# A change to a kernel

A Trainium2 kernel in raw Bass. Each change is traced through the code before it is run; then its result is given, and at the end why.

## The inputs

The reference program's inputs, by name, type and shape:

~~~text
x: float32 [32, 128, 128]
cond_1024: float32 [32, 128]
L0_cond_weight: float32 [128, 128]
L1_cond_conv_b: float32 [128]
L1_cond_Wp: float32 [128, 128]
L1_cond_bp: float32 [128]
L1_cond_Ws: float32 [128, 64]
L1_cond_bs: float32 [64]
L1_cond_A_log: float32 [64]
L1_cond_dt_log: float32 [64]
L1_cond_Wo: float32 [64, 128]
L1_cond_bo: float32 [128]
L2_cond_W: float32 [128, 256]
L2_cond_b: float32 [128]
L2_cond_alpha: float32 [128]
L3_cond_Wxz: float32 [128, 128]
L3_cond_bxz: float32 [128]
L3_cond_Whz: float32 [128, 128]
L3_cond_bhz: float32 [128]
L3_cond_Wxr: float32 [128, 128]
L3_cond_bxr: float32 [128]
L3_cond_Whr: float32 [128, 128]
L3_cond_bhr: float32 [128]
L3_cond_Wxh: float32 [128, 128]
L3_cond_bxh: float32 [128]
L3_cond_Whh: float32 [128, 128]
L3_cond_bhh: float32 [128]
L3_cond_Whq: float32 [128, 128]
L3_cond_bhq: float32 [128]
~~~

## The kernel

This version passes the check below. Parts that the changes do not touch are left out, as marked.

~~~python
import concourse.bass as bass
from concourse import mybir
from contextlib import ExitStack
BATCH = 32
TIME = 128
CH = 128
N_STATE = 64
COLS = TIME * BATCH
STEPS = 4
CHUNK = STEPS * BATCH
CHUNKS = TIME // STEPS
BANK = 512
SLABS = COLS // BANK
BLOCK = 32
WINDOWS = TIME // BLOCK
WCOLS = BLOCK * BATCH
GROUPS = CH // BLOCK
ROWLEN = 2 * BLOCK
HALF_B = BATCH // 2
HALF_T = TIME // 2
FIRST_WEIGHTS = 4
LEAD = 6
EPS = 1e-8
WEIGHTS = ["l0", "ws", "wp_b", "wp_c", "wo", "l2_h", "l2_z",
           "hr", "hz", "hh", "xr", "xz", "xh", "hq"]
VECTORS = ["conv_b", "bp_b", "bp_c", "bs", "bo", "a_log", "dt_log", "l2_b", "alpha",
           "bxr", "bhr", "bxz", "bhz", "bxh", "bhh"]
def build(nc, x, cond, weights, vectors, bhq, out):
    f32 = mybir.dt.float32
    ACT = mybir.ActivationFunctionType
    ALU = mybir.AluOpType
    ctx = ExitStack()
    with ctx:
        def sb(name, shape):
            return ctx.enter_context(nc.sbuf_tensor(name, shape, f32))
        def sem(name):
            return ctx.enter_context(nc.semaphore(name))
        x_nat = sb("x_nat", [128, CHUNKS, CH])
        xT = sb("xT", [CH, COLS])
        xs = sb("xs", [CH, COLS])
# ... lines 41 to 45 left out
        log_in = sb("log_in", [128, TIME * HALF_B + 2])
# ... lines 47 to 60 left out
        condT = sb("condT", [CH, BATCH])
        ysT = sb("ysT", [CH, BATCH])
        ys_sq = sb("ys_sq", [CH, BATCH])
        w0_sq = sb("w0_sq", [CH, CH])
        norm = sb("norm", [CH, 6, BATCH])
        dmod = sb("dmod", [CH, BATCH])
        filt = sb("filt", [CH, ROWLEN])
        filt_end = sb("filt_end", [1, ROWLEN])
        ident = sb("ident", [128, 128])
        flip = sb("flip", [BATCH, BATCH])
        ones = sb("ones", [128, BANK])
        proj_b = sb("proj_b", [128, 2])
        dt_a = sb("dt_a", [128, 2])
        leak = sb("leak", [CH, 1])
        gbias = sb("gbias", [CH, 3])
        dbias = sb("dbias", [CH, 4, CH])
        half = sb("half", [128, 1])
        warm = sb("warm", [128, 1])
        halved = sb("halved", [CH, 2, CH])
        r_sb = sb("r_sb", [CH, BATCH])
        z_sb = sb("z_sb", [CH, BATCH])
# ... lines 82 to 86 left out
        hid = sb("hid", [CH, 2, STEPS, BATCH])
# ... lines 88 to 90 left out
        h2 = sb("h2", [CH, 2, STEPS, BATCH])
        x3 = sb("x3", [CH, 2, CHUNK])
        y_sb = sb("y_sb", [128, 2, CH])
        filt_dram = nc.dram_tensor("filt_dram", [(CH + 1) * ROWLEN], f32, kind="Internal")
        ps = ctx.enter_context(nc.psum_tensor("ps", [128, 8, BANK], f32))
# ... lines 96 to 100 left out
        SMALL = 7
        PROJ_B = 2
        BANK_U = [4, 5, 6, 7]
        BANK_B = [4, 5, 0, 1]
        BANK_C = [6, 7, 2, 3]
        BANK_Y = [(4, 5), (0, 1), (1, 3), (5, 7)]
        def w(name):
            return w_sb[:, WEIGHTS.index(name), :]
        def vec(name):
            k = VECTORS.index(name)
            return v_sb[:, k:k + 1]
        dt = soft[:, TIME * HALF_B + 1:TIME * HALF_B + 2]
        SOFT_AD = slice(TIME * HALF_B, TIME * HALF_B + 2)
        ZERO_DVE = 12
        XS_DVE = 4
        ADD_POOL = 2
        def wait_x1(engine, j):
            if j == 0:
                engine.wait_ge(x1_pool_done, ADD_POOL)
            else:
                engine.wait_ge(x1_done, 2 * (j + 1) - ADD_POOL)
        def win(j):
            return slice(j * BANK, (j + 1) * BANK)
        def bcast(t, n):
            return t[:, :].rearrange("p (o b) -> p o b", o=1).to_broadcast([CH, n, BATCH])
        def tb(t, lo, n):
            return t[:, lo:lo + n].rearrange("p (t b) -> p t b", b=BATCH)
# ... lines 128 to 132 left out
        const_ready = sem("const_ready")
        cond_turned = sem("cond_turned")
        filt_done = sem("filt_done")
        ys_done, sq_done = sem("ys_done"), sem("sq_done")
        norm_mm, norm_in, norm_root, norm_step = (
            sem(n) for n in ("norm_mm", "norm_in", "norm_root", "norm_step"))
        x_turned, xT_done, xs_done, xs_pool_done, l0_mm, l0_scaled, x1_done, x1_pool_done = (
            sem(n) for n in ("x_turned", "xT_done", "xs_done", "xs_pool_done", "l0_mm", "l0_scaled", "x1_done",
                             "x1_pool_done"))
        win_done, conv_mm, conv_done = sem("win_done"), sem("conv_mm"), sem("conv_done")
        pb_mm, pb_done = sem("pb_mm"), sem("pb_done")
        relu_done, abs_done, tanh_done, log_done, soft_done = (
            sem(n) for n in ("relu_done", "abs_done", "tanh_done", "log_done", "soft_done"))
        decay_step, ad_relu, ad_abs, ad_tanh, ad_log = (
            sem(n) for n in ("decay_step", "ad_relu", "ad_abs", "ad_tanh", "ad_log"))
        u_mm, b_mm, c_mm, u_done = sem("u_mm"), sem("b_mm"), sem("c_mm"), sem("u_done")
        c_done = sem("c_done")
        carry_done = sem("carry_done")
        drive_done, scan_done, gated_done, y_mm, x2_done = (
            sem(n) for n in ("drive_done", "scan_done", "gated_done", "y_mm", "x2_done"))
        vec_done = sem("vec_done")
        pre_g, pre_sig, pre_gx, pre_s, pre_h = (
# ... lines 155 to 159 left out
        q_done, zh_done, omz_done, new_done, hid_done, gx_done, s_done = (
            sem(n) for n in ("q_done", "zh_done", "omz_done", "new_done", "hid_done", "gx_done",
                             "s_done"))
# ... lines 163 to 167 left out
        def _(sp_eng):
            sp_eng.dma_start(cond_nat[:, :], cond).then_inc(ld_cond, 16)
            x_v = x.rearrange("b (c s) d -> s b c d", s=STEPS)
            hc = CHUNKS // 2
            def load_x(half):
                for s in range(STEPS):
                    sp_eng.dma_start(x_nat[s * BATCH:(s + 1) * BATCH, half * hc:(half + 1) * hc, :],
                                     x_v[s, :, half * hc:(half + 1) * hc, :]).then_inc(ld_x[half], 16)
            load_x(0)
            sp_eng.wait_ge(filt_done, 2)
            sp_eng.dma_start(filt_dram[0:CH * ROWLEN].rearrange("(d m) -> d m", m=ROWLEN),
                             filt[:, :]).then_inc(st_filt, 16)
            sp_eng.dma_start(filt_dram[CH * ROWLEN:(CH + 1) * ROWLEN].rearrange("(o m) -> o m", o=1),
                             filt_end[:, :]).then_inc(st_filt, 16)
            load_x(1)
            sp_eng.dma_start(w_sb[:, 1:FIRST_WEIGHTS, :],
                             weights[:, 1:FIRST_WEIGHTS, :]).then_inc(ld_w, 16)
            sp_eng.wait_ge(st_filt, 32)
            sp_eng.wait_ge(toep_zero_dve, 1)
            sp_eng.wait_ge(toep_zero_pool, 1)
            for g in range(GROUPS):
                src = bass.AP(filt_dram, g * BLOCK * ROWLEN,
                              [[1, BLOCK], [ROWLEN, BLOCK], [BLOCK, 2], [1, BLOCK]])
                rows = slice(g * BLOCK, (g + 1) * BLOCK)
                sp_eng.dma_start(toep[rows, :, :, rows], src).then_inc(ld_toep, 16)
            sp_eng.dma_start(w_sb[:, FIRST_WEIGHTS:, :],
                             weights[:, FIRST_WEIGHTS:, :]).then_inc(ld_w_rest, 16)
            sp_eng.dma_start(bhq_rows[:, :], bhq.rearrange("(o n) -> o n", o=1)
                             .to_broadcast([128, CH])).then_inc(ld_bhq, 16)
            def send(pair, par, c):
                sp_eng.wait_ge(y_done, c + 1)
                sp_eng.dma_start(out_v[bass.ds(c, 1), :, :, :].rearrange("o s b d -> (o s) b d"),
                                 y_sb[:, par, :]).then_inc(out_sent[par], 16)
            with sp_eng.Fori(0, CHUNKS // 2) as pair:
                send(pair, 0, pair * 2)
                send(pair, 1, pair * 2 + 1)
            for par in range(2):
                sp_eng.wait_ge(out_sent[par], 16 * (CHUNKS // 2 + par))
        @block.gpsimd
        def _(pool):
            nc.gpsimd.memset(ident[:, :], 0.0).then_inc(const_ready, 1)
            nc.gpsimd.memset(flip[:, :], 0.0).then_inc(const_ready, 1)
            pool.wait_ge(const_ready, 2)
            nc.gpsimd.affine_select(out=ident[:, :], in_=ident[:, :], compare_op=ALU.not_equal,
                                    fill=1.0, base=0, pattern=[[-1, 128]],
                                    channel_multiplier=1).then_inc(const_ready, 1)
            nc.gpsimd.affine_select(out=flip[:, :], in_=flip[:, :], compare_op=ALU.not_equal,
                                    fill=1.0, base=1 - BATCH, pattern=[[1, BATCH]],
                                    channel_multiplier=1).then_inc(const_ready, 1)
            nc.gpsimd.memset(ones[:, :], 1.0).then_inc(const_ready, 1)
            nc.gpsimd.memset(filt[:, :], 0.0).then_inc(const_ready, 1)
            nc.gpsimd.memset(filt_end[:, :], 0.0).then_inc(const_ready, 1)
            nc.gpsimd.memset(half[:, :], 0.5).then_inc(const_ready, 1)
            nc.gpsimd.memset(decay_t[:, :, :], 1.0).then_inc(const_ready, 1)
            pool.wait_ge(const_ready, 9)
            nc.gpsimd.memset(decay_t[:, :, 0:1], 0.0).then_inc(const_ready, 1)
            nc.gpsimd.memset(toep[:, ZERO_DVE:, :, :], 0.0).then_inc(toep_zero_pool, 1)
            for q in range(ADD_POOL):
                cols = slice(q * BANK, (q + 1) * BANK)
                pool.wait_ge(l0_scaled, q + 1)
                nc.gpsimd.tensor_tensor(x1[:, cols], x1[:, cols], xT[:, cols],
                                        ALU.add).then_inc(x1_pool_done, 1)
            pool.wait_ge(ys_done, 2)
            for q in range(XS_DVE, SLABS):
                pool.wait_ge(xT_done, q + 1)
                nc.gpsimd.tensor_tensor(tb(xs, q * BANK, BANK), tb(xT, q * BANK, BANK),
                                        bcast(ysT, BANK // BATCH), ALU.mult).then_inc(xs_pool_done, 1)
        @block.scalar
        def _(act):
            act.dma_start(w_sb[:, 0, :], weights[:, 0, :]).then_inc(ld_w0, 16)
            act.dma_start(v_sb[:, :], vectors).then_inc(ld_v, 16)
            act.wait_ge(norm_in, 1)
            nc.scalar.activation(norm[:, 1, :], norm[:, 0, :], ACT.Sqrt).then_inc(norm_root, 1)
            k_log = VECTORS.index("a_log")
            log_pair = v_sb[:, k_log:k_log + 2]
            def decay_parts():
                nc.scalar.activation(soft[:, SOFT_AD], log_pair, ACT.Relu).then_inc(ad_relu, 1)
                nc.scalar.activation(log_in[:, SOFT_AD], log_pair, ACT.Abs).then_inc(ad_abs, 1)
                act.wait_ge(ad_abs, 1)
                nc.scalar.activation(log_in[:, SOFT_AD], log_in[:, SOFT_AD], ACT.Tanh,
                                     scale=0.5).then_inc(ad_tanh, 1)
                act.wait_ge(ad_tanh, 1)
                nc.scalar.activation(log_in[:, SOFT_AD], log_in[:, SOFT_AD], ACT.Ln,
                                     scale=0.5, bias=half[:, 0:1]).then_inc(ad_log, 1)
                nc.scalar.activation(warm[:, :], half[:, :], ACT.Tanh)
            def copy_u(j):
                act.wait_ge(u_mm, j + 1)
                nc.scalar.activation(u_sb[:, win(j)], ps[:, BANK_U[j], :], ACT.Identity,
                                     bias=vec("bs")).then_inc(u_done, 1)
            act.wait_ge(const_ready, 8)
            act.wait_ge(ld_v, 16)
            for q in range(SLABS):
                act.wait_ge(x_turned, q + 1)
                nc.scalar.activation(xT[:, q * BANK:(q + 1) * BANK], ps[:, q % 2, :],
                                     ACT.Copy).then_inc(xT_done, 1)
                if q == SLABS // 2 + 2:
                    copy_u(0)
            for j in range(1, WINDOWS):
                copy_u(j)
            decay_parts()
            def absolute(j):
                act.wait_ge(b_mm, j + 1)
                nc.scalar.activation(log_in[:, win(j)], ps[:, BANK_B[j], :], ACT.Abs,
                                     bias=proj_b[:, 0:1]).then_inc(abs_done, 1)
            def tanh_b(j):
                act.wait_ge(abs_done, j + 1)
                nc.scalar.activation(log_in[:, win(j)], log_in[:, win(j)], ACT.Tanh,
                                     scale=0.5).then_inc(tanh_done, 1)
            def log_b(j):
                act.wait_ge(tanh_done, j + 1)
                nc.scalar.activation(log_in[:, win(j)], log_in[:, win(j)], ACT.Ln,
                                     scale=0.5, bias=half[:, 0:1]).then_inc(log_done, 1)
            def tanh_c(j):
                act.wait_ge(c_mm, j + 1)
                nc.scalar.activation(gate_c[:, j * BLOCK:(j + 1) * BLOCK, :], ps[:, BANK_C[j], :]
                                     .rearrange("p (t b) -> p t b", b=HALF_B), ACT.Tanh,
                                     bias=proj_b[:, 1:2]).then_inc(c_done, 1)
            def lead_step(t):
                act.wait_ge(pre_g, t + 1)
                nc.scalar.activation(g_sb[:, :], ps_g[:, (t % STEPS) * BATCH:(t % STEPS + 1) * BATCH],
                                     ACT.Tanh, scale=0.5).then_inc(pre_sig, 1)
                act.wait_ge(pre_s, t + 1)
                nc.scalar.activation(h2[:, t // STEPS % 2, t % STEPS, :], s_sb[:, :],
                                     ACT.Tanh, scale=0.5).then_inc(pre_h, 1)
            act.wait_ge(pb_done, 2)
            for h in range(2):
                for j in (2 * h, 2 * h + 1):
                    absolute(j)
                    tanh_b(j)
                if h == 1:
                    tanh_c(2)
                    tanh_c(3)
                log_b(2 * h)
                log_b(2 * h + 1)
                if h == 0:
                    tanh_c(0)
                    tanh_c(1)
            for t in range(LEAD):
                lead_step(t)
            def step(n, k8, l2):
                par, k = k8 // STEPS, k8 % STEPS
                here = slice(k * BATCH, (k + 1) * BATCH)
                par2, k2 = (k8 + LEAD) // STEPS % 2, (k8 + LEAD) % STEPS
                act.wait_ge(r_ready, n)
                nc.scalar.activation(r_sb[:, :], ps_r[par][:, here], ACT.Tanh,
                                     scale=0.5).then_inc(r_sig, 1)
                act.wait_ge(z_ready, n)
                nc.scalar.activation(z_sb[:, :], ps_z[par][:, here], ACT.Tanh,
                                     scale=0.5).then_inc(z_sig, 1)
                if l2:
                    act.wait_ge(g_ready, n)
                    nc.scalar.activation(g_sb[:, :], ps_g[:, k2 * BATCH:(k2 + 1) * BATCH],
                                         ACT.Tanh, scale=0.5).then_inc(g_sig, 1)
                act.wait_ge(c_ready, n)
                nc.scalar.activation(cand_sb[:, :], ps_c[par][:, here], ACT.Tanh).then_inc(c_tanh, 1)
                if l2:
                    act.wait_ge(s_done, n)
                    nc.scalar.activation(h2[:, par2, k2, :], s_sb[:, :], ACT.Tanh,
                                         scale=0.5).then_inc(h2_done, 1)
            pairs = CHUNKS // 2
            with act.Fori(0, pairs - 1) as pair:
                for k8 in range(2 * STEPS):
                    step(pair * (2 * STEPS) + (k8 + 1), k8, True)
            for k8 in range(2 * STEPS):
                step((pairs - 1) * 2 * STEPS + k8 + 1, k8, k8 < 2 * STEPS - LEAD)
        @block.vector
        def _(dve):
            nc.vector.memset(toep[:, 0:ZERO_DVE, :, :], 0.0).then_inc(toep_zero_dve, 1)
            dve.wait_ge(cond_turned, 2)
            dve.wait_ge(const_ready, 7)
            nc.vector.tensor_copy(filt[:, BLOCK - 1:2 * BLOCK - 1],
                                  ps[:, SMALL, BATCH:2 * BATCH]).then_inc(filt_done, 2)
            nc.vector.tensor_copy(condT[:, :], ps[:, SMALL, 0:BATCH]).then_inc(ys_done, 1)
            nc.vector.tensor_scalar(ysT[:, :], ps[:, SMALL, 0:BATCH], float(CH) ** -0.5, None,
                                    ALU.mult).then_inc(ys_done, 1)
            dve.wait_ge(ys_done, 2)
            nc.vector.tensor_tensor(ys_sq[:, :], ysT[:, :], ysT[:, :], ALU.mult).then_inc(sq_done, 1)
            dve.wait_ge(ld_w0, 16)
            nc.vector.tensor_tensor(w0_sq[:, :], w("l0"), w("l0"), ALU.mult).then_inc(sq_done, 1)
            dve.wait_ge(norm_mm, 1)
            nc.vector.tensor_scalar(norm[:, 0, :], ps[:, SMALL, 2 * BATCH:3 * BATCH], EPS, None,
# ... lines 349 to 352 left out
            nc.vector.tensor_tensor(norm[:, 3, :], norm[:, 2, :], norm[:, 2, :],
                                    ALU.mult).then_inc(norm_step, 1)
            dve.wait_ge(norm_step, 2)
            nc.vector.tensor_tensor(norm[:, 4, :], norm[:, 3, :], norm[:, 0, :],
                                    ALU.mult).then_inc(norm_step, 1)
            dve.wait_ge(norm_step, 3)
            nc.vector.tensor_scalar(norm[:, 5, :], norm[:, 4, :], -0.5, 1.5, ALU.mult,
                                    ALU.add).then_inc(norm_step, 1)
            dve.wait_ge(norm_step, 4)
            nc.vector.tensor_tensor(dmod[:, :], norm[:, 2, :], norm[:, 5, :],
                                    ALU.mult).then_inc(norm_step, 1)
            dve.wait_ge(norm_step, 5)
            slab_t = BANK // BATCH
            def finish_x1(q):
                lo = q * BANK
                dve.wait_ge(l0_mm, q + 1)
                nc.vector.tensor_tensor(tb(x1, lo, BANK), ps[:, 2 + q % 2, :]
                                        .rearrange("p (t b) -> p t b", b=BATCH),
                                        bcast(dmod, slab_t), ALU.mult).then_inc(l0_scaled, 1)
                dve.wait_ge(l0_scaled, q + 1)
                if q >= ADD_POOL:
                    nc.vector.tensor_tensor(x1[:, lo:lo + BANK], x1[:, lo:lo + BANK],
                                            xT[:, lo:lo + BANK], ALU.add).then_inc(x1_done, 1)
            def window(j):
                wait_x1(dve, j)
                nc.vector.transpose(
                    x1_win[:, :, j, :].rearrange("p d b -> p b d"),
                    tb(x1, j * WCOLS, WCOLS)[:, ::-1, :].rearrange("p t b -> p b t")
                ).then_inc(win_done, 1)
            def scale_x(q):
                dve.wait_ge(xT_done, q + 1)
                nc.vector.tensor_tensor(tb(xs, q * BANK, BANK), tb(xT, q * BANK, BANK),
                                        bcast(ysT, slab_t), ALU.mult).then_inc(xs_done, 1)
            scale_x(0)
            for q in range(SLABS):
# ... lines 388 to 393 left out
                    window(1)
            window(2)
            window(3)
            dve.wait_ge(ld_v, 16)
            dve.wait_ge(pb_mm, 2)
            nc.vector.tensor_tensor(proj_b[:, 0:1], ps[:, PROJ_B, 0:1], vec("bp_b"),
                                    ALU.add).then_inc(pb_done, 1)
            nc.vector.tensor_tensor(proj_b[:, 1:2], ps[:, PROJ_B, 1:2], vec("bp_c"),
                                    ALU.add).then_inc(pb_done, 1)
            dve.wait_ge(const_ready, 10)
            nc.vector.tensor_scalar(leak[:, :], vec("alpha"), -2.0, 2.0, ALU.mult,
                                    ALU.add).then_inc(vec_done, 1)
            for k, gate in enumerate(("r", "z", "h")):
                nc.vector.tensor_tensor(gbias[:, k:k + 1], vec("bx" + gate), vec("bh" + gate),
                                        ALU.add).then_inc(vec_done, 1)
            dve.wait_ge(vec_done, 4)
            for k in range(3):
                nc.vector.tensor_scalar(dbias[:, k, :], ident[:, :], gbias[:, k:k + 1], None,
                                        ALU.mult).then_inc(vec_done, 1)
            nc.vector.tensor_scalar(dbias[:, 3, :], ident[:, :], vec("l2_b"), None,
                                    ALU.mult).then_inc(vec_done, 1)
            def turn_back(j):
                dve.wait_ge(conv_mm, 1)
                src = ps[:, :, :].rearrange("p a (m j b) -> p j b (a m)", j=WINDOWS, b=BATCH)
                nc.vector.transpose(tb(conv, j * WCOLS, WCOLS).rearrange("p t b -> p b t"),
                                    src[:, j, :, :]).then_inc(conv_done, 1)
            def relu_b(j):
                dve.wait_ge(abs_done, j + 1)
                nc.vector.tensor_scalar(soft[:, win(j)], ps[:, BANK_B[j], :], proj_b[:, 0:1], 0.0,
                                        ALU.add, ALU.max).then_inc(relu_done, 1)
            def half_cols(j):
                return slice(j % 2 * BLOCK, (j % 2 + 1) * BLOCK)
            def soft_window(j):
                dve.wait_ge(log_done, j + 1)
                dve.wait_ge(relu_done, j + 1)
                nc.vector.tensor_tensor(soft[:, win(j)], soft[:, win(j)], log_in[:, win(j)],
                                        ALU.subtract).then_inc(soft_done, 1)
            def drive_window(j):
                dve.wait_ge(soft_done, j + 2)
                dve.wait_ge(u_done, j + 1)
                nc.vector.tensor_tensor(
                    drive[:, j // 2, :, half_cols(j)].rearrange("p b t -> p t b"),
                    u_sb[:, win(j)].rearrange("p (t b) -> p t b", b=HALF_B),
                    soft[:, win(j)].rearrange("p (t b) -> p t b", b=HALF_B),
                    ALU.mult).then_inc(drive_done, 1)
            def scan(h):
                dve.wait_ge(drive_done, 2 * (h + 1))
                if h == 1:
                    nc.vector.scalar_tensor_tensor(
                        out=drive[:, 1, :, 0:1], in0=state[:, 0, :, HALF_T - 1:HALF_T],
                        scalar=dt_a[:, 1:2], in1=drive[:, 1, :, 0:1],
                        op0=ALU.mult, op1=ALU.add).then_inc(carry_done, 1)
                    dve.wait_ge(carry_done, 1)
                nc.vector.tensor_tensor_scan(state[:, h, :, :].rearrange("p b t -> p (b t)"),
                                             decay_t[:, :, :].rearrange("p b t -> p (b t)"),
                                             drive[:, h, :, :].rearrange("p b t -> p (b t)"),
                                             0.0, ALU.mult, ALU.add).then_inc(scan_done, 1)
            def gate_window(j):
                dve.wait_ge(c_done, j + 1)
                dve.wait_ge(scan_done, j // 2 + 1)
                nc.vector.scalar_tensor_tensor(
                    out=gated[:, j * BLOCK:(j + 1) * BLOCK, :],
                    in0=state[:, j // 2, :, half_cols(j)].rearrange("p b t -> p t b"),
                    scalar=dt, in1=gate_c[:, j * BLOCK:(j + 1) * BLOCK, :],
                    op0=ALU.mult, op1=ALU.mult).then_inc(gated_done, 1)
            def x2_window(j):
                dve.wait_ge(y_mm, j + 1)
                for hb in range(2):
                    cols = slice(hb * HALF_B, (hb + 1) * HALF_B)
                    nc.vector.scalar_tensor_tensor(
                        out=tb(x2, j * WCOLS, WCOLS)[:, :, cols],
                        in0=ps[:, BANK_Y[j][hb], :].rearrange("p (t b) -> p t b", b=HALF_B),
                        scalar=vec("bo"), in1=tb(x1, j * WCOLS, WCOLS)[:, :, cols],
                        op0=ALU.add, op1=ALU.add).then_inc(x2_done, 1)
            def lead_step(t):
                dve.wait_ge(pre_sig, t + 1)
                nc.vector.scalar_tensor_tensor(
                    out=gx_sb[:, :], in0=g_sb[:, :], scalar=1.0, in1=x2[:, t * BATCH:(t + 1) * BATCH],
                    op0=ALU.add, op1=ALU.mult).then_inc(pre_gx, 1)
                dve.wait_ge(pre_gx, t + 1)
                nc.vector.scalar_tensor_tensor(
                    out=s_sb[:, :], in0=h2[:, (t - 1) // STEPS % 2, (t - 1) % STEPS, :],
                    scalar=leak[:, :], in1=gx_sb[:, :], op0=ALU.mult, op1=ALU.add
                ).then_inc(pre_s, 1)
                if t % STEPS == STEPS - 1:
                    c = t // STEPS
                    dve.wait_ge(pre_h, t + 2)
                    nc.vector.tensor_tensor(x3[:, c % 2, :], x2[:, c * CHUNK:(c + 1) * CHUNK],
                                            h2[:, c % 2, :, :].rearrange("p s b -> p (s b)"),
                                            ALU.add).then_inc(x3_done, 1)
            dve.wait_ge(ld_w_rest, 16)
            for k, name in enumerate(("hr", "hh")):
                nc.vector.tensor_scalar(halved[:, k, :], w(name), 0.5, None,
                                        ALU.mult).then_inc(vec_done, 1)
            dve.wait_ge(ad_log, 1)
            nc.vector.tensor_tensor(soft[:, SOFT_AD], soft[:, SOFT_AD], log_in[:, SOFT_AD],
                                    ALU.subtract).then_inc(soft_done, 1)
            dve.wait_ge(soft_done, 1)
            nc.vector.tensor_tensor(dt_a[:, 0:1], soft[:, SOFT_AD.start:SOFT_AD.start + 1], dt,
                                    ALU.mult).then_inc(decay_step, 1)
            dve.wait_ge(decay_step, 1)
            nc.vector.tensor_scalar(dt_a[:, 1:2], dt_a[:, 0:1], -1.0, 1.0, ALU.mult,
                                    ALU.add).then_inc(decay_step, 1)
            dve.wait_ge(decay_step, 2)
            nc.vector.tensor_scalar(decay_t[:, :, :], decay_t[:, :, :], dt_a[:, 1:2], None,
                                    ALU.mult).then_inc(decay_step, 1)
            dve.wait_ge(pb_done, 2)
            dve.wait_ge(decay_step, 3)
            for j in range(WINDOWS):
                turn_back(j)
            relu_b(0)
            relu_b(1)
            soft_window(0)
            drive_window(0)
            soft_window(1)
            drive_window(1)
            scan(0)
            gate_window(0)
            gate_window(1)
            dve.wait_ge(ys_done, 2)
            nc.vector.tensor_copy(h2[:, 1, STEPS - 1, :], condT[:, :]).then_inc(pre_h, 1)
            nc.vector.tensor_copy(hid[:, 1, STEPS - 1, :], condT[:, :]).then_inc(hid_done, 1)
            relu_b(2)
            relu_b(3)
            x2_window(0)
            soft_window(2)
            x2_window(1)
            dve.wait_ge(pre_h, 1)
            dve.wait_ge(x2_done, 2)
            lead_step(0)
            drive_window(2)
            lead_step(1)
            soft_window(3)
            drive_window(3)
            lead_step(2)
            scan(1)
            lead_step(3)
            gate_window(2)
            gate_window(3)
            lead_step(4)
            x2_window(2)
            lead_step(5)
            x2_window(3)
            dve.wait_ge(x2_done, 2 * WINDOWS)
            dve.wait_ge(ld_bhq, 16)
            nc.vector.memset(y_sb[:, 1, :], 0.0).then_inc(out_sent[1], 16)
            def send_y(c, par, sent):
                if not isinstance(sent, int) or sent > 0:
                    dve.wait_ge(out_sent[par], sent)
                dve.wait_ge(y_ready, c + 1)
                nc.vector.tensor_tensor(y_sb[:, par, :], ps_y, bhq_rows[:, :],
                                        ALU.add).then_inc(y_done, 1)
            def step(n, t_off, k8, l2, out_chunk, out_count):
                par, k = k8 // STEPS, k8 % STEPS
                prev = hid[:, (k8 - 1) // STEPS % 2, (k8 - 1) % STEPS, :]
                t2 = k8 + LEAD
                par2, k2 = t2 // STEPS % 2, t2 % STEPS
                prev2 = h2[:, (t2 - 1) // STEPS % 2, (t2 - 1) % STEPS, :]
                dve.wait_ge(r_sig, n)
                dve.wait_ge(hid_done, n)
                nc.vector.scalar_tensor_tensor(out=q_sb[:, :], in0=r_sb[:, :], scalar=1.0, in1=prev,
                                               op0=ALU.add, op1=ALU.mult).then_inc(q_done, 1)
                dve.wait_ge(z_sig, n)
                nc.vector.scalar_tensor_tensor(out=zh_sb[:, :], in0=z_sb[:, :], scalar=1.0, in1=prev,
                                               op0=ALU.add, op1=ALU.mult).then_inc(zh_done, 1)
                nc.vector.tensor_scalar(omz_sb[:, :], z_sb[:, :], -0.5, 0.5, ALU.mult,
                                        ALU.add).then_inc(omz_done, 1)
                if l2:
                    dve.wait_ge(g_sig, n)
                    col = t_off + (k8 + LEAD) * BATCH
                    nc.vector.scalar_tensor_tensor(
                        out=gx_sb[:, :], in0=g_sb[:, :], scalar=1.0, in1=x2[:, bass.ds(col, BATCH)],
                        op0=ALU.add, op1=ALU.mult).then_inc(gx_done, 1)
                dve.wait_ge(c_tanh, n)
                dve.wait_ge(omz_done, n)
                nc.vector.tensor_tensor(new_sb[:, :], omz_sb[:, :], cand_sb[:, :],
                                        ALU.mult).then_inc(new_done, 1)
                if l2:
                    dve.wait_ge(gx_done, n)
                    nc.vector.scalar_tensor_tensor(out=s_sb[:, :], in0=prev2, scalar=leak[:, :],
                                                   in1=gx_sb[:, :], op0=ALU.mult,
                                                   op1=ALU.add).then_inc(s_done, 1)
                dve.wait_ge(new_done, n)
                nc.vector.scalar_tensor_tensor(out=hid[:, par, k, :], in0=zh_sb[:, :], scalar=0.5,
                                               in1=new_sb[:, :], op0=ALU.mult,
                                               op1=ALU.add).then_inc(hid_done, 1)
                if k == 1 and out_count is not None:
                    send_y(out_chunk, 1 - par, out_count)
                if l2 and k2 == STEPS - 1:
                    dve.wait_ge(h2_done, n)
                    lo = t_off + (k8 + LEAD - (STEPS - 1)) * BATCH
                    nc.vector.tensor_tensor(x3[:, par2, :], x2[:, bass.ds(lo, CHUNK)],
                                            h2[:, par2, :, :].rearrange("p s b -> p (s b)"),
                                            ALU.add).then_inc(x3_done, 1)
# ... lines 588 to 601 left out
        def _(pe):
            def mm(o, lhsT, rhs, start=True, stop=True):
                return nc.tensor.matmul(o, lhsT, rhs, start=start, stop=stop, skip_group_check=True)
            def keep_streaming(o, times=1):
                for _ in range(times):
                    mm(o, ident[:, :], ones[:, 0:o.shape[-1]])
            FREE = 4
# ... lines 609 to 621 left out
            def turn_x(q):
# ... lines 623 to 628 left out
                for i in range(per):
                    last = nc.tensor.transpose(ps[:, q % 2, i * CHUNK:(i + 1) * CHUNK],
                                               x_nat[:, q * per + i, :], ident[:, :])
                last.then_inc(x_turned, 1)
            def l0(q):
                if q < XS_DVE:
                    pe.wait_ge(xs_done, q + 1)
                else:
                    pe.wait_ge(xs_pool_done, q + 1 - XS_DVE)
                if q >= 2:
                    pe.wait_ge(l0_scaled, q - 1)
                mm(ps[:, 2 + q % 2, :], w("l0"), xs[:, q * BANK:(q + 1) * BANK]).then_inc(l0_mm, 1)
            def conv_channel(i):
                bank, at = i // per, i % per * CHUNK
                rhs = x1_win[:, i, :, :].rearrange("p j b -> p (j b)")
                mm(ps[:, bank, at:at + CHUNK], toep[:, i, 0, :], rhs, stop=False)
                return mm(ps[:, bank, at + BATCH:at + CHUNK], toep[:, i, 1, :],
                          rhs[:, 0:(WINDOWS - 1) * BATCH], start=False)
            def batch_halves(name, src, j, bank, done):
                for hb in range(2):
                    rhs = tb(src, j * WCOLS, WCOLS)[:, :, hb * HALF_B:(hb + 1) * HALF_B]
                    last = mm(ps[hb * N_STATE:(hb + 1) * N_STATE, bank, :],
                              w(name)[:, 0:N_STATE], rhs)
                last.then_inc(done, 1)
            def project_b(j):
                if j == 0:
                    pe.wait_ge(conv_done, WINDOWS)
                batch_halves("wp_b", conv, j, BANK_B[j], b_mm)
            def project_c(j):
                batch_halves("wp_c", conv, j, BANK_C[j], c_mm)
            def project_y(j):
                pe.wait_ge(gated_done, j + 1)
                if j < 2:
                    pe.wait_ge(relu_done, 2 * (j + 1))
                elif j == 2:
                    pe.wait_ge(c_done, WINDOWS)
                    pe.wait_ge(x2_done, 4)
                for swap in range(2):
                    project_y_half(j, swap)
            def project_y_half(j, swap):
# ... lines 669 to 674 left out
                if swap:
                    last.then_inc(y_mm, 1)
            turn_x(0)
            for q in range(SLABS):
# ... lines 679 to 692 left out
            pe.wait_ge(ld_v, 16)
            pe.wait_ge(l0_scaled, SLABS)
            for k, name in enumerate(("wp_b", "wp_c")):
                mm(ps[:, PROJ_B, k:k + 1], w(name), vec("conv_b")).then_inc(pb_mm, 1)
            keep_streaming(ps[:, 0, :], 2)
            pe.wait_ge(win_done, WINDOWS)
            pe.wait_ge(ld_toep, 16 * GROUPS)
            pe.wait_ge(u_done, WINDOWS)
            pe.wait_ge(pb_done, 2)
            for i in range(BLOCK):
                last = conv_channel(i)
            last.then_inc(conv_mm, 1)
            for j in range(WINDOWS):
                project_b(j)
            for j in range(WINDOWS):
                project_c(j)
            pe.wait_ge(ld_w_rest, 16)
            pe.wait_ge(relu_done, 1)
            keep_streaming(ps[:, BANK_B[0], :], 2)
            project_y(0)
            project_y(1)
            DIAG = {"r": 0, "z": 1, "h": 2, "g": 3}
            def bias(o, gate):
                return mm(o, dbias[:, DIAG[gate], :], ones[:, 0:CHUNK], stop=False)
            def project(o, name, rhs):
                return mm(o, w(name), rhs, start=False)
            def project_twice(o, name, rhs):
                return mm(o, halved[:, ("hr", "hh").index(name), :], rhs, start=False)
            def at_step(o, k):
                return o[:, k * BATCH:(k + 1) * BATCH]
            pe.wait_ge(vec_done, 10)
            pe.wait_ge(c_done, 2)
            pe.wait_ge(x2_done, 2)
            def lead_step(t):
                if t % STEPS == 0:
                    if t:
                        pe.wait_ge(pre_sig, t)
                    bias(ps_g, "g")
                    project(ps_g, "l2_z", x2[:, t * BATCH:t * BATCH + CHUNK])
                pe.wait_ge(pre_h, t + 1)
                project(at_step(ps_g, t % STEPS), "l2_h",
                        h2[:, (t - 1) // STEPS % 2, (t - 1) % STEPS, :]).then_inc(pre_g, 1)
            spare = ps[:, 7, :]
            lead_step(0)
            keep_streaming(spare, 1)
            lead_step(1)
            keep_streaming(spare, 1)
            lead_step(2)
            keep_streaming(spare, 1)
            lead_step(3)
            keep_streaming(spare, 1)
            lead_step(4)
            project_y(2)
            pe.wait_ge(x3_done, 1)
            pe.wait_ge(x2_done, 4)
            for gate, o in (("r", ps_r), ("z", ps_z), ("h", ps_c)):
                bias(o[0], gate)
                project(o[0], "x" + gate, x3[:, 0, :])
            lead_step(5)
            pe.wait_ge(hid_done, 1)
            h_init = hid[:, 1, STEPS - 1, :]
            project(at_step(ps_r[0], 0), "hr", h_init).then_inc(r_ready, 1)
            project(at_step(ps_z[0], 0), "hz", h_init).then_inc(z_ready, 1)
            project_y(3)
            pe.wait_ge(pre_h, LEAD + 1)
            project(at_step(ps_g, LEAD % STEPS), "l2_h",
                    h2[:, (LEAD - 1) // STEPS % 2, (LEAD - 1) % STEPS, :]).then_inc(g_ready, 1)
            pe.wait_ge(x2_done, 6)
            keep_streaming(ps[:, 1, :], 2)
            pe.wait_ge(x2_done, 2 * WINDOWS)
            def fill(slot, pair, par, first, last_chunk, no_l2):
                nxt = 1 - par
                if slot == 1 and not first:
                    mm(ps_y, x3[:, nxt, :], ident[:, :], start=False).then_inc(y_ready, 1)
                elif slot > 9 or last_chunk or slot == 1 or (slot in (4, 5) and no_l2):
                    if slot > 9 and not last_chunk:
                        if not first:
                            pe.wait_ge(y_done, pair * 2 + par)
                        keep_streaming(ps_y)
                    else:
                        keep_streaming(ps_c[nxt])
                if last_chunk:
                    return
                if slot == 2:
                    bias(ps_r[nxt], "r")
                if slot == 3:
                    bias(ps_z[nxt], "z")
                if slot == 4 and not no_l2:
                    pe.wait_ge(g_sig, pair * (2 * STEPS) + (par * STEPS + 2))
                    bias(ps_g, "g")
                if slot == 5 and not no_l2:
                    lo = pair * (2 * CHUNK) + (par + 2) * CHUNK
                    project(ps_g, "l2_z", x2[:, bass.ds(lo, CHUNK)])
                if slot == 6:
                    bias(ps_c[nxt], "h")
                if slot == 7:
                    pe.wait_ge(x3_done, pair * 2 + (par + 2))
                    project(ps_r[nxt], "xr", x3[:, nxt, :])
                if slot == 8:
                    project(ps_z[nxt], "xz", x3[:, nxt, :])
                if slot == 9:
                    project(ps_c[nxt], "xh", x3[:, nxt, :])
            def step(pair, k8, peeled, last):
                par, k = k8 // STEPS, k8 % STEPS
                n = pair * (2 * STEPS) + (k8 + 1)
                first = peeled and par == 0
                last_chunk = last and par == 1
                no_l2 = last
                nxt8 = (k8 + 1) % (2 * STEPS)
                npar, nk = nxt8 // STEPS, nxt8 % STEPS
                if last and k8 == 2 * STEPS - 1:
                    pe.wait_ge(q_done, n)
                    project_twice(at_step(ps_c[par], k), "hh", q_sb[:, :]).then_inc(c_ready, 1)
                    return
                pe.wait_ge(q_done, n)
                project_twice(at_step(ps_c[par], k), "hh", q_sb[:, :]).then_inc(c_ready, 1)
                for slot in {0: (1, 2), 1: (4, 5), 2: (7, 8), 3: (9, 10)}[k]:
                    fill(slot, pair, par, first, last_chunk, no_l2)
                pe.wait_ge(zh_done, n)
                project_twice(at_step(ps_r[npar], nk), "hr", zh_sb[:, :])
                pe.wait_ge(new_done, n)
                project(at_step(ps_r[npar], nk), "hr", new_sb[:, :]).then_inc(r_ready, 1)
                pe.wait_ge(hid_done, n + 1)
                project(at_step(ps_z[npar], nk), "hz", hid[:, par, k, :]).then_inc(z_ready, 1)
                t2 = k8 + 1 + LEAD
                if not last or k8 + 1 < 2 * STEPS - LEAD:
                    pe.wait_ge(h2_done, n)
                    project(at_step(ps_g, t2 % STEPS), "l2_h",
                            h2[:, (t2 - 1) // STEPS % 2, (t2 - 1) % STEPS, :]).then_inc(g_ready, 1)
                if k < STEPS - 1:
                    fill({0: 3, 1: 6, 2: 10}[k], pair, par, first, last_chunk, no_l2)
                else:
                    if not first:
                        pe.wait_ge(y_done, pair * 2 + par)
                    mm(ps_y, hid[:, par, :, :].rearrange("p s b -> p (s b)"), w("hq"), stop=False)
# ... lines 828 to 840 left out
def kernel(**inputs):
# ... lines 842 to 874 left out
    args = [nc.dram_tensor(k, a.shape, mybir.dt.from_np(a.dtype), kind="ExternalInput").ap()
            for k, a in arrays.items()]
    out = nc.dram_tensor("out", i["x"].shape, mybir.dt.float32, kind="ExternalOutput").ap()
# ... lines 878 to 881 left out
~~~

## The check

Each version is built for the chip and then run in the instruction-level simulator with its race detector on. The run must end, and the outputs must be finite and agree with the reference within bounds. A version can fail by a data race, a semaphore race, a deadlock, NaN or inf, wrong values, a read of memory that it has not written, or a refusal by the build. The simulator fills memory that was never written with NaN and refuses most reads of bytes that still belong to an earlier tile.

## Change 1, to the kernel above

~~~diff
--- before.py
+++ after.py
@@ -69,7 +69,7 @@
         ident = sb("ident", [128, 128])
         flip = sb("flip", [BATCH, BATCH])
         ones = sb("ones", [128, BANK])
-        proj_b = sb("proj_b", [128, 2])
+        proj_b = sb("proj_b", [128, 3])
         dt_a = sb("dt_a", [128, 2])
         leak = sb("leak", [CH, 1])
         gbias = sb("gbias", [CH, 3])
@@ -139,10 +139,11 @@
         x_turned, xT_done, xs_done, xs_pool_done, l0_mm, l0_scaled, x1_done, x1_pool_done = (
             sem(n) for n in ("x_turned", "xT_done", "xs_done", "xs_pool_done", "l0_mm", "l0_scaled", "x1_done",
                              "x1_pool_done"))
-        win_done, conv_mm, conv_done = sem("win_done"), sem("conv_mm"), sem("conv_done")
+        win_done, conv_mm, conv_copied, conv_done = (
+            sem(n) for n in ("win_done", "conv_mm", "conv_copied", "conv_done"))
         pb_mm, pb_done = sem("pb_mm"), sem("pb_done")
-        relu_done, abs_done, tanh_done, log_done, soft_done = (
-            sem(n) for n in ("relu_done", "abs_done", "tanh_done", "log_done", "soft_done"))
+        relu_done, abs_pool_done, abs_dve_done, tanh_done, log_done, soft_done = (
+            sem(n) for n in ("relu_done", "abs_pool_done", "abs_dve_done", "tanh_done", "log_done", "soft_done"))
         decay_step, ad_relu, ad_abs, ad_tanh, ad_log = (
             sem(n) for n in ("decay_step", "ad_relu", "ad_abs", "ad_tanh", "ad_log"))
         u_mm, b_mm, c_mm, u_done = sem("u_mm"), sem("b_mm"), sem("c_mm"), sem("u_done")
@@ -232,6 +233,10 @@
                 pool.wait_ge(xT_done, q + 1)
                 nc.gpsimd.tensor_tensor(tb(xs, q * BANK, BANK), tb(xT, q * BANK, BANK),
                                         bcast(ysT, BANK // BATCH), ALU.mult).then_inc(xs_pool_done, 1)
+            for j in (0, 2):
+                pool.wait_ge(tanh_done, j + 1)
+                nc.gpsimd.tensor_scalar(log_in[:, win(j)], log_in[:, win(j)], 0.0, None,
+                                        ALU.abs_max).then_inc(abs_pool_done, 1)
         @block.scalar
         def _(act):
             act.dma_start(w_sb[:, 0, :], weights[:, 0, :]).then_inc(ld_w0, 16)
@@ -265,16 +270,12 @@
             for j in range(1, WINDOWS):
                 copy_u(j)
             decay_parts()
-            def absolute(j):
+            def tanh_b(j):
                 act.wait_ge(b_mm, j + 1)
-                nc.scalar.activation(log_in[:, win(j)], ps[:, BANK_B[j], :], ACT.Abs,
-                                     bias=proj_b[:, 0:1]).then_inc(abs_done, 1)
-            def tanh_b(j):
-                act.wait_ge(abs_done, j + 1)
-                nc.scalar.activation(log_in[:, win(j)], log_in[:, win(j)], ACT.Tanh,
-                                     scale=0.5).then_inc(tanh_done, 1)
+                nc.scalar.activation(log_in[:, win(j)], ps[:, BANK_B[j], :], ACT.Tanh,
+                                     bias=proj_b[:, 2:3], scale=0.5).then_inc(tanh_done, 1)
             def log_b(j):
-                act.wait_ge(tanh_done, j + 1)
+                act.wait_ge((abs_pool_done, abs_dve_done)[j % 2], j // 2 + 1)
                 nc.scalar.activation(log_in[:, win(j)], log_in[:, win(j)], ACT.Ln,
                                      scale=0.5, bias=half[:, 0:1]).then_inc(log_done, 1)
             def tanh_c(j):
@@ -289,25 +290,23 @@
                 act.wait_ge(pre_s, t + 1)
                 nc.scalar.activation(h2[:, t // STEPS % 2, t % STEPS, :], s_sb[:, :],
                                      ACT.Tanh, scale=0.5).then_inc(pre_h, 1)
-            act.wait_ge(pb_done, 2)
-            for h in range(2):
-                for j in (2 * h, 2 * h + 1):
-                    absolute(j)
-                    tanh_b(j)
-                if h == 1:
-                    tanh_c(2)
-                    tanh_c(3)
-                log_b(2 * h)
-                log_b(2 * h + 1)
-                if h == 0:
-                    tanh_c(0)
-                    tanh_c(1)
+            for bank in range(SLABS):
+                act.wait_ge(conv_mm, bank + 1)
+                nc.scalar.activation(xs[:, bank * BANK:(bank + 1) * BANK], ps[:, bank, :],
+                                     ACT.Copy).then_inc(conv_copied, 1)
+            act.wait_ge(pb_done, 3)
+            for j in range(WINDOWS):
+                tanh_b(j)
+            for j in range(WINDOWS):
+                log_b(j)
+            for j in range(WINDOWS):
+                tanh_c(j)
             for t in range(LEAD):
                 lead_step(t)
-            def step(n, k8, l2):
+            def gates(n, k8, l2):
                 par, k = k8 // STEPS, k8 % STEPS
                 here = slice(k * BATCH, (k + 1) * BATCH)
-                par2, k2 = (k8 + LEAD) // STEPS % 2, (k8 + LEAD) % STEPS
+                k2 = (k8 + LEAD) % STEPS
                 act.wait_ge(r_ready, n)
                 nc.scalar.activation(r_sb[:, :], ps_r[par][:, here], ACT.Tanh,
                                      scale=0.5).then_inc(r_sig, 1)
@@ -318,6 +317,10 @@
                     act.wait_ge(g_ready, n)
                     nc.scalar.activation(g_sb[:, :], ps_g[:, k2 * BATCH:(k2 + 1) * BATCH],
                                          ACT.Tanh, scale=0.5).then_inc(g_sig, 1)
+            def candidate(n, k8, l2):
+                par, k = k8 // STEPS, k8 % STEPS
+                here = slice(k * BATCH, (k + 1) * BATCH)
+                par2, k2 = (k8 + LEAD) // STEPS % 2, (k8 + LEAD) % STEPS
                 act.wait_ge(c_ready, n)
                 nc.scalar.activation(cand_sb[:, :], ps_c[par][:, here], ACT.Tanh).then_inc(c_tanh, 1)
                 if l2:
@@ -325,11 +328,16 @@
                     nc.scalar.activation(h2[:, par2, k2, :], s_sb[:, :], ACT.Tanh,
                                          scale=0.5).then_inc(h2_done, 1)
             pairs = CHUNKS // 2
+            steps = 2 * STEPS
+            gates(1, 0, True)
             with act.Fori(0, pairs - 1) as pair:
-                for k8 in range(2 * STEPS):
-                    step(pair * (2 * STEPS) + (k8 + 1), k8, True)
-            for k8 in range(2 * STEPS):
-                step((pairs - 1) * 2 * STEPS + k8 + 1, k8, k8 < 2 * STEPS - LEAD)
+                for k8 in range(steps):
+                    candidate(pair * steps + (k8 + 1), k8, True)
+                    gates(pair * steps + (k8 + 2), (k8 + 1) % steps, True)
+            for k8 in range(steps):
+                candidate((pairs - 1) * steps + k8 + 1, k8, k8 < steps - LEAD)
+                if k8 + 1 < steps:
+                    gates((pairs - 1) * steps + k8 + 2, k8 + 1, k8 + 1 < steps - LEAD)
         @block.vector
         def _(dve):
             nc.vector.memset(toep[:, 0:ZERO_DVE, :, :], 0.0).then_inc(toep_zero_dve, 1)
@@ -400,6 +408,9 @@
                                     ALU.add).then_inc(pb_done, 1)
             nc.vector.tensor_tensor(proj_b[:, 1:2], ps[:, PROJ_B, 1:2], vec("bp_c"),
                                     ALU.add).then_inc(pb_done, 1)
+            dve.wait_ge(pb_done, 2)
+            nc.vector.tensor_scalar(proj_b[:, 2:3], proj_b[:, 0:1], 0.5, None,
+                                    ALU.mult).then_inc(pb_done, 1)
             dve.wait_ge(const_ready, 10)
             nc.vector.tensor_scalar(leak[:, :], vec("alpha"), -2.0, 2.0, ALU.mult,
                                     ALU.add).then_inc(vec_done, 1)
@@ -413,12 +424,16 @@
             nc.vector.tensor_scalar(dbias[:, 3, :], ident[:, :], vec("l2_b"), None,
                                     ALU.mult).then_inc(vec_done, 1)
             def turn_back(j):
-                dve.wait_ge(conv_mm, 1)
-                src = ps[:, :, :].rearrange("p a (m j b) -> p j b (a m)", j=WINDOWS, b=BATCH)
+                dve.wait_ge(conv_copied, SLABS)
+                src = xs[:, :].rearrange("p (m j b) -> p j b m", j=WINDOWS, b=BATCH)
                 nc.vector.transpose(tb(conv, j * WCOLS, WCOLS).rearrange("p t b -> p b t"),
                                     src[:, j, :, :]).then_inc(conv_done, 1)
+            def abs_b(j):
+                dve.wait_ge(tanh_done, j + 1)
+                nc.vector.tensor_scalar(log_in[:, win(j)], log_in[:, win(j)], 0.0, None,
+                                        ALU.abs_max).then_inc(abs_dve_done, 1)
             def relu_b(j):
-                dve.wait_ge(abs_done, j + 1)
+                dve.wait_ge(tanh_done, j + 1)
                 nc.vector.tensor_scalar(soft[:, win(j)], ps[:, BANK_B[j], :], proj_b[:, 0:1], 0.0,
                                         ALU.add, ALU.max).then_inc(relu_done, 1)
             def half_cols(j):
@@ -497,12 +512,17 @@
             dve.wait_ge(decay_step, 2)
             nc.vector.tensor_scalar(decay_t[:, :, :], decay_t[:, :, :], dt_a[:, 1:2], None,
                                     ALU.mult).then_inc(decay_step, 1)
-            dve.wait_ge(pb_done, 2)
+            dve.wait_ge(pb_done, 3)
             dve.wait_ge(decay_step, 3)
             for j in range(WINDOWS):
                 turn_back(j)
+            abs_b(1)
             relu_b(0)
             relu_b(1)
+            abs_b(3)
+            dve.wait_ge(ys_done, 2)
+            nc.vector.tensor_copy(h2[:, 1, STEPS - 1, :], condT[:, :]).then_inc(pre_h, 1)
+            nc.vector.tensor_copy(hid[:, 1, STEPS - 1, :], condT[:, :]).then_inc(hid_done, 1)
             soft_window(0)
             drive_window(0)
             soft_window(1)
@@ -510,30 +530,27 @@
             scan(0)
             gate_window(0)
             gate_window(1)
-            dve.wait_ge(ys_done, 2)
-            nc.vector.tensor_copy(h2[:, 1, STEPS - 1, :], condT[:, :]).then_inc(pre_h, 1)
-            nc.vector.tensor_copy(hid[:, 1, STEPS - 1, :], condT[:, :]).then_inc(hid_done, 1)
             relu_b(2)
             relu_b(3)
+            soft_window(2)
             x2_window(0)
-            soft_window(2)
-            x2_window(1)
+            drive_window(2)
+            soft_window(3)
+            drive_window(3)
             dve.wait_ge(pre_h, 1)
             dve.wait_ge(x2_done, 2)
             lead_step(0)
-            drive_window(2)
+            x2_window(1)
             lead_step(1)
-            soft_window(3)
-            drive_window(3)
+            scan(1)
             lead_step(2)
-            scan(1)
-            lead_step(3)
             gate_window(2)
             gate_window(3)
+            lead_step(3)
+            x2_window(2)
             lead_step(4)
-            x2_window(2)
+            x2_window(3)
             lead_step(5)
-            x2_window(3)
             dve.wait_ge(x2_done, 2 * WINDOWS)
             dve.wait_ge(ld_bhq, 16)
             nc.vector.memset(y_sb[:, 1, :], 0.0).then_inc(out_sent[1], 16)
@@ -651,8 +668,7 @@
                               w(name)[:, 0:N_STATE], rhs)
                 last.then_inc(done, 1)
             def project_b(j):
-                if j == 0:
-                    pe.wait_ge(conv_done, WINDOWS)
+                pe.wait_ge(conv_done, j + 1)
                 batch_halves("wp_b", conv, j, BANK_B[j], b_mm)
             def project_c(j):
                 batch_halves("wp_c", conv, j, BANK_C[j], c_mm)
@@ -701,14 +717,17 @@
             pe.wait_ge(pb_done, 2)
             for i in range(BLOCK):
                 last = conv_channel(i)
-            last.then_inc(conv_mm, 1)
+                if i % per == per - 1:
+                    last.then_inc(conv_mm, 1)
+            pe.wait_ge(conv_copied, 1)
+            keep_streaming(ps[:, 0, :], 2)
             for j in range(WINDOWS):
                 project_b(j)
             for j in range(WINDOWS):
                 project_c(j)
             pe.wait_ge(ld_w_rest, 16)
             pe.wait_ge(relu_done, 1)
-            keep_streaming(ps[:, BANK_B[0], :], 2)
+            keep_streaming(ps[:, BANK_B[0], :], 5)
             project_y(0)
             project_y(1)
             DIAG = {"r": 0, "z": 1, "h": 2, "g": 3}
@@ -740,9 +759,10 @@
             lead_step(2)
             keep_streaming(spare, 1)
             lead_step(3)
+            project_y(2)
             keep_streaming(spare, 1)
             lead_step(4)
-            project_y(2)
+            project_y(3)
             pe.wait_ge(x3_done, 1)
             pe.wait_ge(x2_done, 4)
             for gate, o in (("r", ps_r), ("z", ps_z), ("h", ps_c)):
@@ -753,13 +773,11 @@
             h_init = hid[:, 1, STEPS - 1, :]
             project(at_step(ps_r[0], 0), "hr", h_init).then_inc(r_ready, 1)
             project(at_step(ps_z[0], 0), "hz", h_init).then_inc(z_ready, 1)
-            project_y(3)
             pe.wait_ge(pre_h, LEAD + 1)
             project(at_step(ps_g, LEAD % STEPS), "l2_h",
                     h2[:, (LEAD - 1) // STEPS % 2, (LEAD - 1) % STEPS, :]).then_inc(g_ready, 1)
-            pe.wait_ge(x2_done, 6)
-            keep_streaming(ps[:, 1, :], 2)
             pe.wait_ge(x2_done, 2 * WINDOWS)
+            keep_streaming(ps[:, 1, :], 1)
             def fill(slot, pair, par, first, last_chunk, no_l2):
                 nxt = 1 - par
                 if slot == 1 and not first:
~~~

### Trace

1. Hunks in order.
 - `proj_b` goes from 2 to 3 columns.
 - Semaphores: `conv_copied`, `abs_pool_done` and `abs_dve_done` are new; `abs_done` goes.
 - Pool gains `abs_max` on `log_in` windows 0 and 2.
 - ACT: `absolute` goes, and `tanh_b` reads PSUM with `proj_b[:, 2:3]`. Eight copies PSUM→`xs` are added, and the b/log/c order changes. `step` is split into `gates` and `candidate`.
 - DVE: a third `pb_done`, `turn_back` from `xs`, `abs_b(1)` and `abs_b(3)`, an earlier `h2`/`hid` init, and a new order of the tail.
 - PE: `project_b(j)` waits `conv_done` j+1, `conv_mm` counts per bank, streaming into bank 0 is added, `project_y(2)` and `project_y(3)` come earlier, and streaming counts change.

2. `proj_b` and `pb_done`. DVE writes columns 0 and 1 (count 2), waits 2, then writes column 2 from column 0 (count 3). ACT waits `pb_done` 3 before `tanh_b`. PE still waits 2, which covers both reads of bank 2; the third increment reads only SBUF. `dve.wait_ge(pb_done, 3)` is met by DVE's own earlier instruction. No fault.

3. `conv_mm`. `conv_channel` places 4 channels of 128 columns in a 512-column bank, so `i % per == per - 1` holds at i = 3, 7, ..., 31: eight increments, `SLABS` = 8. ACT copies bank 0 at count 1, bank 3 at 4, bank 7 at 8. Does PE write a bank being copied? When bank 0 is read, PE is on bank 1 or later. Matmuls complete in program order by the Trainium skill's TensorE page, so the last one of a bank signals the whole bank. Afterwards `pe.wait_ge(conv_copied, 1)` frees bank 0 for `keep_streaming(ps[:, 0, :], 2)`, while ACT may be on banks 1 to 7. No collision.

4. Who still uses `xs` when ACT writes it? The printed readers are the `l0(q)` matmuls, which come earlier on PE than `conv_mm` 1. The writers were DVE and Pool, and `l0` waited for them through `xs_done` and `xs_pool_done`. ACT is thus ordered after all. Some buffer declarations are left out, so an alias of `xs` cannot be checked from the print. The readers of the new data are `turn_back(j)` after `conv_copied` 8. The old flat index was bank*512 + m*128 + j*32 + b; the new one is m*128 + j*32 + b with m in 0..31. It names the same channel, so the transpose gets the same 32x32 blocks, now in SBUF.

5. `project_b(j)` with `conv_done` j+1. It reads only window j of `conv`. It writes banks 4, 5, 0, 1; the first `conv_done` implies all eight copies are finished, so every bank is free. `project_c` follows `project_b(3)`, hence `conv_done` 4, and writes 6, 7, 2, 3, free as well.

6. Values: `tanh_b` gives tanh(0.5*x + 0.5*b). Its absolute value equals tanh(|x+b|/2) as tanh is odd. `abs_max` with 0.0 gives that absolute value. Ln(0.5*t + 0.5) is as before. Operands are SBUF fp32, so Pool touches no PSUM.

7. Abs handshakes. Pool waits `tanh_done` 1 and 3; DVE waits 2 and 4. `log_b` waits pool≥1, dve≥1, pool≥2, dve≥2 for j = 0..3: right producer each time, one incrementing engine per semaphore. The windows are disjoint, and `SOFT_AD` starts at column 2048, past `win(3)`. Can DVE block ACT? `abs_b(3)` waits `tanh_done` 4, which ACT reaches before any `log_b`, with PE needing only `conv_done` 4. All four `turn_back` calls come earlier on DVE. Closed.

8. Bank conflicts of `relu_b`. It waits `tanh_done` j+1, after ACT's read of the same bank. PE overwrites bank 4 (five streams) only at `relu_done` 1, banks 4 and 5 at 2, banks 0 and 1 at 4. `relu_done` 1 also implies ACT's read of bank 4 is over. ACT's later `tanh_c` reads are in 6, 7, 2, 3. Clean.

9. Early init. `h2[:, 1, 3, :]` and `hid[:, 1, 3, :]` come from `condT` with the `ys_done` wait moved along. `pre_h` has its first increment from DVE; ACT's first needs `pre_g` 1, which needs `pre_h` 1, so no other increment can stand in for it.

10. DVE tail, deadlock hunt. soft(2) and soft(3) need only ACT logs from other engines; `x2_window(0)` needs `y_mm` 1, and `project_y(0)` has `gated_done` 1 and `relu_done` 2. `project_y(1)` needs `gated_done` 2 and `relu_done` 4, both issued earlier. Lead 0 needs PE with `x2_done` 2: done. `x2_window(1)` gets `y_mm` 2. Lead 1, `scan(1)` (`drive_done` 4), lead 2, gates 2 and 3 (`c_done` 4), lead 3. PE after its lead 3 runs `project_y(2)` with `gated_done` 3, `c_done` 4, `x2_done` 4. DVE's lead 3 needs PE's lead 3 and `pre_h` 5, both independent of `project_y(2)`. Then `x2_window(2)` takes `y_mm` 3, lead 4, `x2_window(3)` takes `y_mm` 4. PE's lead 5 waits `x3_done` 1, given in DVE's lead 3. No cycle. `soft_done` counts still rise 1, 2, ..., 5, as `drive_window`'s j+2 expects.

11. Does the earlier `project_y(3)` hit a live bank? It writes 5 and 7. Bank 5 was last read by `x2_window(0)`, and PE has passed `x2_done` 4. Bank 7 was read by `tanh_c(1)` (`c_done` 4 passed) and then took `spare` streams, all before it on PE. The gate bank declarations are left out. In the old order `ps_r[0]`, `ps_z[0]` and `ps_c[0]` were filled before `project_y(3)` and had to survive it, so they are not in 5 or 7. They also preceded any wait for `x2_window(2)`, so the passing code keeps them off 1 and 3. Filling them after `project_y(3)` therefore destroys nothing. `ps_g` likewise survived it. `project_y_half` is partly left out.

12. The removed `x2_done` 6 wait only guarded streaming into bank 1; that stream now follows `x2_done` 8. The loop starts after the same 8.

13. ACT rotation. `gates(1, 0)`, then the loop does candidate n, gates n+1. Pair 0, k8=0: candidate 1, gates 2. Middle, pair p, k8=7: candidate 8p+8, gates 8p+9 with k8 index 0. The last looped pair ends with gates (pairs-1)*8+1 with l2 True, matching 0 < 2. In the tail, gates at index 1 have l2 True and 2..7 False; candidates 0 and 1 True. The instruction sequence equals the old one, so PE and DVE counts still meet.

14. Weighing: no race, cycle or value fault was found. The riskiest new access is ACT's write of `xs` and read of banks under a running convolution; `act.wait_ge(conv_mm, bank + 1)` closes it, with `dve.wait_ge(conv_copied, SLABS)` for the reader. What remains open is hidden aliasing and acceptance of `abs_max` on Pool, on which the Trainium skill does not say. The forecast is a pass.

Verdict before the run: it passes the check (chance of passing: 86 in 100).

### Result

The version was refused by the build.

~~~text
AssertionError: tensor_scalar on nc.gpsimd: op0=abs_max and op1=bypass must each be one of bypass, add, subtract, mult, max, min, is_equal, is_gt, is_ge, is_le, is_lt, the Pool engine's TENSOR_SCALAR op set (neuron-cc: NCC_IXCG966 "Instruction engine check failed (Pool)"; a bit-vector op pair is a Vector-engine-only form there, NCC_IBIR766). not_equal and the bit-vector ops run on nc.vector.tensor_scalar; divide, pow, mod and abs_max on neither engine's tensor_scalar
  line 896, in kernel: build(nc, *args, out)
  line 207, in build: @block.gpsimd
  line 238, in _: nc.gpsimd.tensor_scalar(log_in[:, win(j)], log_in[:, win(j)], 0.0, None,
~~~

## Trying a fix

The message says that Pool's `tensor_scalar` does not take `abs_max`, and that neither engine's `tensor_scalar` does. The change's loop `for j in (0, 2)` sets it off at line 238. `abs_b` on DVE holds the same slip, which the first refusal hides. Step 14 left only Pool's acceptance open. A repair must form |t| from accepted operations; this one keeps the same engines. On DVE, one `scalar_tensor_tensor` gives max(-t, t). On Pool, t + max(-2t, 0) needs `mult`, `max` and the already used `ALU.add`, plus scratch and a semaphore between the two instructions. `drive[:, 1]` supplies the scratch: its first printed writer, `drive_window(2)`, follows `log_done` 3 and so `abs_pool_done` 2. Its declaration is left out; waiting for `conv_done` 4 covers a likely sharing with `xs`.

~~~diff
--- before.py
+++ after.py
@@ -143,4 +143,5 @@
             sem(n) for n in ("win_done", "conv_mm", "conv_copied", "conv_done"))
         pb_mm, pb_done = sem("pb_mm"), sem("pb_done")
+        neg_done = sem("neg_done")
         relu_done, abs_pool_done, abs_dve_done, tanh_done, log_done, soft_done = (
             sem(n) for n in ("relu_done", "abs_pool_done", "abs_dve_done", "tanh_done", "log_done", "soft_done"))
@@ -234,8 +235,13 @@
                 nc.gpsimd.tensor_tensor(tb(xs, q * BANK, BANK), tb(xT, q * BANK, BANK),
                                         bcast(ysT, BANK // BATCH), ALU.mult).then_inc(xs_pool_done, 1)
+            pool.wait_ge(conv_done, WINDOWS)
             for j in (0, 2):
+                neg = drive[:, 1, :, :].rearrange("p b t -> p (b t)")[:, win(j // 2)]
                 pool.wait_ge(tanh_done, j + 1)
-                nc.gpsimd.tensor_scalar(log_in[:, win(j)], log_in[:, win(j)], 0.0, None,
-                                        ALU.abs_max).then_inc(abs_pool_done, 1)
+                nc.gpsimd.tensor_scalar(neg, log_in[:, win(j)], -2.0, 0.0, ALU.mult,
+                                        ALU.max).then_inc(neg_done, 1)
+                pool.wait_ge(neg_done, j // 2 + 1)
+                nc.gpsimd.tensor_tensor(log_in[:, win(j)], log_in[:, win(j)], neg,
+                                        ALU.add).then_inc(abs_pool_done, 1)
         @block.scalar
         def _(act):
@@ -431,6 +437,7 @@
             def abs_b(j):
                 dve.wait_ge(tanh_done, j + 1)
-                nc.vector.tensor_scalar(log_in[:, win(j)], log_in[:, win(j)], 0.0, None,
-                                        ALU.abs_max).then_inc(abs_dve_done, 1)
+                nc.vector.scalar_tensor_tensor(
+                    out=log_in[:, win(j)], in0=log_in[:, win(j)], scalar=-1.0,
+                    in1=log_in[:, win(j)], op0=ALU.mult, op1=ALU.max).then_inc(abs_dve_done, 1)
             def relu_b(j):
                 dve.wait_ge(tanh_done, j + 1)
~~~

No `abs_max` remains, and t + max(-2t, 0) is exactly |t|. The two Pool windows use separate halves of `drive[:, 1]`, so neither overwrites the other's scratch. `conv_done` 4 depends on no Pool absolute, so the added wait closes no cycle. The remaining risks are a hidden alias of `drive`, the `max` form of `scalar_tensor_tensor`, and a second fault of the change that the build refusal hid. A pass is more likely than not. Chance of passing: 74 in 100.

The patched version passed the check.

The run confirms that these instructions build on both engines and give the intended values; it was not run on a chip. The patch cures the fault for the check and keeps the split of the windows. It also adds an order: `pool.wait_ge(conv_done, WINDOWS)` holds window 0 until all four `turn_back` calls finish, against a guessed sharing in left-out lines. No run tested that wait alone; a separate scratch tensor would be another place.

## Why change 1 failed

The deciding rule comes from the message: the build accepts an operation only if it is in the op set of that instruction on that engine. The message names no condition on the operands' memory or on the order of events. Before the change `ACT.Abs`, an activation function on the Scalar engine, took every printed absolute value, so no `tensor_scalar` had to supply one.

On a chip. The build refuses this version, so no program exists and nothing reaches a chip.

The trace in hindsight. Step 6 went wrong by what it left out. Its sentence "Operands are SBUF fp32, so Pool touches no PSUM" holds, but it tests the memory and not the operation. That the pair (`tensor_scalar`, `abs_max`) is legal was assumed, on Pool and for `abs_b` on the Vector engine alike. Step 7 then checked handshakes of instructions that cannot be built.

Step 14 named hidden aliasing and "acceptance of `abs_max` on Pool" as open, so not only Pool's acceptance, as the section on the fix has it. It left out the Vector use and still gave 86. It also ranked the `xs` copies as the riskiest new access.

The printed diff was enough to raise the doubt, though not to settle it. `ALU.abs_max` occurs nowhere in the printed lines of the passing kernel, where Pool compute is `memset`, `affine_select` and `tensor_tensor`. The counts in step 7 hold on recount, and the patched version keeps them.

To carry over. When a change moves an elementwise operation to another engine or instruction, check the triple of engine, instruction and ALU op as well as the operands' memory. For `tensor_scalar`, the message rules out `abs_max` on both Pool and Vector, while `scalar_tensor_tensor` with `mult` by -1.0 and `max` built and passed on Vector, as did `tensor_scalar` with `mult` and `max` followed by a `tensor_tensor` add on Pool.
